# A change to a kernel

A Trainium2 kernel in raw Bass. Each change is traced through the code before it is run; then its result is given, and at the end why.

## The inputs

From the reference program:

~~~python
kernel_name = 'mk_flamingo_gated_d2_seqx_r4_e5d1b3'
~~~

The reference program's inputs, by name, type and shape:

~~~text
x: float32 [8, 100, 256]
ctx_768: float32 [8, 361, 192]
g_xattn: float32 [2]
g_ffn: float32 [2]
L0_xattn_Wq: float32 [256, 256]
L0_xattn_bq: float32 [256]
L0_xattn_Wk: float32 [192, 256]
L0_xattn_bk: float32 [256]
L0_xattn_Wv: float32 [192, 256]
L0_xattn_bv: float32 [256]
L0_xattn_W1: float32 [256, 512]
L0_xattn_b1: float32 [512]
L0_xattn_W2: float32 [512, 256]
L0_xattn_b2: float32 [256]
L0_ffn_w_router: float32 [256, 8]
L0_ffn_w1: float32 [8, 256, 1024]
L0_ffn_b1: float32 [8, 1024]
L0_ffn_w2: float32 [8, 1024, 256]
L0_ffn_b2: float32 [8, 256]
L1_xattn_W_d2v: float32 [256, 192]
L1_xattn_b_d2v: float32 [256]
L1_xattn_W_img: float32 [256, 256]
L1_xattn_b_img: float32 [256]
L1_xattn_W_txt: float32 [256, 256]
L1_xattn_b_txt: float32 [256]
L1_xattn_W_att0: float32 [128, 256]
L1_xattn_b_att0: float32 [128]
L1_xattn_W_att1: float32 [128, 256]
L1_xattn_b_att1: float32 [128]
L1_xattn_W_f1: float32 [1024, 512]
L1_xattn_b_f1: float32 [1024]
L1_xattn_W_f2: float32 [256, 1024]
L1_xattn_b_f2: float32 [256]
L1_ffn_sim_matrix: float32 [256, 16]
L1_ffn_gates: float32 [16]
L1_ffn_q_proj: float32 [16, 256, 128]
L1_ffn_k_proj: float32 [16, 256, 128]
L1_ffn_v_proj: float32 [16, 256, 128]
L1_ffn_o_proj: float32 [16, 128, 256]
~~~

## The kernel

This version passes the check below. Parts that the changes do not touch are left out, as marked.

~~~python
from contextlib import ExitStack
import concourse.bass as bass
import numpy as np
from concourse import mybir
ALU = mybir.AluOpType
ACT = mybir.ActivationFunctionType
AX = mybir.AxisListType
F32 = mybir.dt.float32
BF16 = mybir.dt.bfloat16
I32 = mybir.dt.int32
U32 = mybir.dt.uint32
RMAX = bass.bass_isa.ReduceOp.max
RADD = bass.bass_isa.ReduceOp.add
P = 128
B, N, D = 8, 100, 256
T = B * N
HT = T // 2
M, DT = 361, 192
KC = DT // 2
H, HD = 16, 16
CH = [(0, 121), (121, 121), (242, 119)]
CW = 121
F0 = 512
E0, FE = 8, 1024
KF = FE // P
SLOTS = P
OVER = T // SLOTS
TILES = E0 + OVER
E1, HE = 16, 128
BIT_F = 1024
STAGE = 14004
VW = HD + 1
EXTRA = [[(0, j) for j in range(0, 6)], [(0, j) for j in range(6, 12)], [(0, j) for j in range(12, 16)], [], [],
         [(1, j) for j in range(0, 6)], [(1, j) for j in range(6, 12)], [(1, j) for j in range(12, 16)]]
OWN = (0, 3, 6)
MAGIC = 12582912.0
EPS = 1e-5
BIG = 1e30
CONST = {}
# ... lines 40 to 44 left out
CONST_W = _at
COLS = {"bq": 0, "bk": 2, "b1": 4, "d2v": 8, "img": 10, "att": 12, "txt": 14, "f1": 16, "bv": 24}
COLS_W = 28
ROWS = {"bv": (0, 256), "b2": (256, 512), "att": (512, 768), "f2": (768, 1024),
        "gates": (1024, 1040), "gx": (1040, 1042), "gf": (1042, 1044)}
ROWS_W = 1044
TERN = {}
# ... lines 52 to 56 left out
TERN_W = _at
TERN_NAMES = list(TERN)
CTX_PART = (0, 1, 2, 2, 3, 3, 4, 4)
CTX_PARTS = ((0, 1), (1, 2), (2, 4), (4, 6), (6, 8))
RAW = {"f1": 0}
_at = 5776
for _name in ("f2", "txt", "att0", "att1", "d2v", "img"):
    RAW[_name] = _at
    _at += TERN[_name][1]
FIRST = [0]
UNIT, CHAIN = {}, {}
for _n in range(B):
    _y = FIRST[-1] + 1
    for _u in range(12):
        UNIT[_n, _u] = _y
        _y += 1
        if _u % 2 == 1 and _u // 2 < len(EXTRA[_n]):
            CHAIN[EXTRA[_n][_u // 2]] = _y
            _y += 1
    FIRST.append(_y)
def shape_constants():
    c = np.zeros((P, CONST_W), np.float32)
    def put(name, value):
        a, b = CONST[name]
        c[:, a:b][:value.shape[0]] = value
    i = np.arange(P)
    put("ident", np.eye(P, dtype=np.float32))
    put("ones", np.ones((P, P), np.float32))
    put("before", (i[:N, None] < i[None, :N]).astype(np.float32))
    put("quadmask", (i[:, None] % 64 // HD == i[None, :4]).astype(np.float32))
    put("rowmask", np.stack([i % 64 < 3, (i % 64 >= 32) & (i % 64 < 35)], 1).astype(np.float32))
    e = np.arange(E0)
    put("lower", np.tile((e[None, :] < e[:, None]).astype(np.float32).reshape(1, -1), (P, 1)))
    put("bounds", np.tile(np.arange(1, OVER + 1, dtype=np.float32) * SLOTS, (P, 1)))
    put("base", np.tile(e.astype(np.float32) * SLOTS, (P, 1)))
    put("rev8", np.tile((E0 - e).astype(np.float32), (P, 1)))
    put("rev16", np.tile((E1 - np.arange(E1)).astype(np.float32), (P, 1)))
    put("over", np.tile(np.arange(OVER, dtype=np.float32), (P, 1)))
    return c
def flamingo(nc, d):
    ctx = ExitStack()
    with ctx:
        def sb(name, shape, dt=F32):
            return ctx.enter_context(nc.sbuf_tensor(name, shape, dt))
        def sem(name):
            return ctx.enter_context(nc.semaphore(name))
# ... lines 103 to 111 left out
        wabs = sb("wabs", [P, 14])
        scol = sb("scol", [P, 64])
        kvT = sb("kvT", [P, 2, B, M])
        kvt_region = sb("kvt", [P, 3 * B * 2 * P])
        kvt = kvt_region[0:CW, :].rearrange("p (c b a n) -> p c b a n", c=3, b=B, a=2)
        avg = sb("avg", [P, 2, B])
        w_a = sb("w_a", [P, 1552])
        stats = sb("stats", [N, B, 6])
        tile_expert = sb("tile_expert", [1, OVER], I32)
        slot_of = sb("slot_of", [N, B], U32)
        region = sb("region", [P, 11552])
        stage = sb("stage", [P, STAGE])
        banks = ctx.enter_context(nc.psum_tensor("bank", [P, 8, 512], F32))
        psum = [banks[:, i, :] for i in range(8)]
        def const(name, n=P):
            a, b = CONST[name]
            return consts[0:n, a:b]
        ident = const("ident")
        def raw(name):
            p, w, _ = TERN[name]
            home = stage if name == "f1" else region
            return home[0:p, RAW[name]:RAW[name] + w]
        def weight(name):
            p, w, at = TERN[name]
            return tern[0:p, at:at + w]
# ... lines 137 to 150 left out
        def cut(n):
            at[0] += n
            return stage[:, at[0] - n:at[0]]
# ... lines 154 to 189 left out
        def cut_r(n):
            at_r[0] += n
            return region[:, at_r[0] - n:at_r[0]]
# ... lines 193 to 236 left out
        S = {n: sem(n) for n in (
# ... lines 238 to 246 left out
            "txt_mm", "txt_out", "fsum_done", "bs_mm", "bmax", "bexp", "bnorm", "bturned", "bturn_out",
            "bpv_mm", "f_done", "f1_mm", "f1_out", "q1_done", "f2_mm", "h1_scale", "h1_scaled", "x3_done",
            "sq_done", "simsq_done", "simn_mm", "lg_mm", "lg_act", "lg_vec", "w_done", "wT_mm", "wT_out",
            "wT_stored", "w0_mm", "p_in0", "p_in1", "wb_in0", "wb_in1", "xw_done", "qkv_mm", "qkv_out",
            "vt_mm", "vt_out", "ls_mm", "lmax", "lexp", "lnorm", "lturned", "lturn_out", "lpv_mm", "o_ready",
            "o_in0", "o_in1", "wz_in0", "wz_in1", "z_done", "out_mm", "yT_out", "y_turned", "x4_done",
            "out_stored", "dve_step", "act_step", "gates_done", "unit_max", "thresholds", "pool_step", "below_done", "large_in", "large_abs", "zero_tile_set", "f2_abs",
            "w_kv_in", "ctx_mm", "ctx_out", "v_ones", "f2_in", "qm_done", "x_mm", "x_max", "nm_done", "y_mm_a", "y_out_a", "zo_out",
            "t_mm", "on_done", "f_mm", "txt_ready", "consts_bf", "w1_small_in")}
        block = ctx.enter_context(nc.Block())
        def add_out(dve, a, b):
            dve.wait_ge(S["bpv_mm"], B * a + b + 1)
            dst = fT[:, :, b * N:(b + 1) * N]
            dve.scalar_tensor_tensor(dst, psum[5 + b % 2][:, None, 0:N].to_broadcast([P, 2, N]), 0.1, dst,
                                     ALU.mult, ALU.add).then_inc(S["f_done"], 1)
        @block.sync
        def _(sp):
            def load_context(part):
                b0, b1 = CTX_PARTS[part]
                sp.dma_start(ctx_a[0:KC, :, b0:b1], d["ctxT"][:, :, b0:b1]).then_inc(S[f"ctx_in{part}"], 16)
# ... lines 267 to 282 left out
            for k in range(2):
                sp.dma_start(cols[:, 24 + k:25 + k], d["rows"][0, k * P:(k + 1) * P, None]).then_inc(S["small_in"], 16)
            sp.dma_start(raw("f1"), d["t_f1"]).then_inc(S["large_in"], 16)
            sp.dma_start(w_1[0], d["w_1"][:, 0]).then_inc(S["ffn_in"], 16)
            sp.wait_ge(S["ctx_mm"], 5 * B)
# ... lines 288 to 290 left out
            def load_expert(u, e):
                sp.dma_start(e_w1[u], d["e_w1"][e]).then_inc(S[f"w1_in{u}"], 16)
            def load_expert_2(u, e):
                sp.dma_start(e_w2[u], d["e_w2"][e]).then_inc(S[f"w2_in{u}"], 16)
            def load_bias(u, e):
                sp.dma_start(e_b1[u], d["e_b1"][e]).then_inc(S[f"w2_in{u}"], 16)
                sp.dma_start(e_b2[u], d["e_b2"][bass.ds(e, 1), :].to_broadcast([P, D])).then_inc(S[f"w2_in{u}"], 16)
# ... lines 298 to 304 left out
            def reload(u, t, e):
                sp.wait_ge(S["h_mm"], t * 2 - 2)
                load_expert(u, e)
                sp.wait_ge(S["y_mm"], t - 1)
                load_expert_2(u, e)
                sp.wait_ge(S["y_out"], t + 1)
                load_bias(u, e)
# ... lines 312 to 319 left out
            def load_weights(u, e):
                sp.dma_start(w_bc[u], d["w_dram"][bass.ds(e, 1), :].to_broadcast([P, T])).then_inc(S[f"wb_in{u}"], 16)
            def load_proj(u, e):
                sp.dma_start(p_w[u], d["p_qkv"][e]).then_inc(S[f"p_in{u}"], 16)
# ... lines 324 to 336 left out
            def load_out(u, e):
                sp.dma_start(w_bc[u], d["w_dram"][bass.ds(e, 1), :].to_broadcast([P, T])).then_inc(S[f"wz_in{u}"], 16)
            def load_out_w(u, e):
                sp.dma_start(o_w[u], d["p_o"][e]).then_inc(S[f"o_in{u}"], 16)
# ... lines 341 to 350 left out
            for b in range(B):
                sp.wait_ge(S["x4_done"], b + 1)
                sp.dma_start(d["out"][b], x[:, b, :]).then_inc(S["out_stored"], 16)
            sp.wait_ge(S["out_stored"], 16 * B)
        @block.gpsimd
        def _(pool):
            def reduce_all(n, col, op):
                pool.wait_ge(S["max_part"], n)
                pool.partition_all_reduce(scol[:, col + 1:col + 2], scol[:, col:col + 1], P, op)\
                    .then_inc(S["max_all"], 1)
            pool.memset(zero_tile[:, :], 0.0).then_inc(S["zero_tile_set"], 1)
            reduce_all(1, 0, RMAX)
            pool.wait_ge(S["w_abs"], 1)
            pool.partition_all_reduce(wabs[:, 7:12], wabs[:, 0:5], P, RADD).then_inc(S["w_abs_all"], 1)
            def below(name):
                i, p = TERN_NAMES.index(name), TERN[name][0]
                return pool.tensor_scalar(weight(name), raw(name), ws[0:p, 1, i:i + 1], None, ALU.is_lt)
            def spread_q(b):
                if b == 2:
                    pool.wait_ge(S["ctx_mm"], 5 * B)
                if b >= 3:
                    pool.wait_ge(S["y_mm_a"], FIRST[b - 2])
                pool.tensor_tensor(qm[b % 3], qT[:, :, None, b * N:(b + 1) * N].to_broadcast([P, 2, 4, N]),
                                   const("quadmask")[:, None, :, None].to_broadcast([P, 2, 4, N]),
                                   ALU.mult).then_inc(S["qm_done"], 1)
            pool.wait_ge(S["q_out"], 4)
            pool.wait_ge(S["consts_in"], 16)
            spread_q(0)
            pool.wait_ge(S["w_abs"], 2)
            pool.partition_all_reduce(wabs[:, 13:14], wabs[:, 6:7], P, RADD).then_inc(S["w_abs_all"], 1)
            i, p = TERN_NAMES.index("txt"), TERN["txt"][0]
            pool.wait_ge(S["thresholds"], 1)
            below("txt").then_inc(S["pool_step"], 1)
            pool.wait_ge(S["pool_step"], 1)
            pool.tensor_scalar(raw("txt"), raw("txt"), wabs[0:p, i:i + 1], None, ALU.is_gt).then_inc(S["pool_step"], 1)
            pool.wait_ge(S["pool_step"], 2)
            pool.tensor_tensor(weight("txt"), raw("txt"), weight("txt"), ALU.subtract).then_inc(S["txt_ready"], 1)
            spread_q(1)
            spread_q(2)
            for b in range(3, 6):
                spread_q(b)
            reduce_all(2, 4, RMAX)
            pool.wait_ge(S["w_abs"], 3)
            pool.partition_all_reduce(wabs[:, 12:13], wabs[:, 5:6], P, RADD).then_inc(S["w_abs_all"], 1)
            for b in range(6, B):
                spread_q(b)
            reduce_all(3, 8, RMAX)
            pool.wait_ge(S["zero_tile_set"], 1)
            for t in range(TILES + 2):
                pool.dma_start(d["x_slots"][t * SLOTS:(t + 1) * SLOTS, :], zero_tile[:, :])\
                    .then_inc(S["zeroed"], 16)
# ... lines 402 to 407 left out
            def load_tile(u, t):
                pool.dma_start(xs[u], d["x_slots"][bass.ds(t * SLOTS, SLOTS), :]).then_inc(S[f"xs_in{u}"], 16)
# ... lines 410 to 426 left out
        def _(dve):
            steps = [0]
            def link(ins):
                steps[0] += 1
                ins.then_inc(S["dve_step"], 1)
                dve.wait_ge(S["dve_step"], steps[0])
            def token_stats(b):
                return dve.bn_stats(stats[:, b, :], x[:, b, :])
            def layernorm(k, last_stats):
                link(last_stats)
                for b in range(B):
                    ins = dve.bn_aggr(mv[:, b, :], stats[:, b, :])
                link(ins)
                dve.tensor_scalar(var[:, :], mv[:, :, 1], EPS, None, ALU.add).then_inc(S["ln_var"], 1)
                dve.wait_ge(S["ln_std"], k)
                link(dve.reciprocal(rstd[:, :], std[:, :]))
                for b in range(B):
                    dve.tensor_scalar(xn[:, b, :], x[:, b, :], mv[:, b, 0:1], rstd[:, b:b + 1],
                                      ALU.subtract, ALU.mult).then_inc(S["ln_out"], 1)
            def scale_of(n, col, w):
                dve.wait_ge(S["max_all"], n)
                link(dve.tensor_scalar(scol[:, col + 2:col + 3], scol[:, col + 1:col + 2], 1e-8, 1.0 / 127.0,
                                       ALU.max, ALU.mult))
                link(dve.reciprocal(scol[:, col + 3:col + 4], scol[:, col + 2:col + 3]))
                a = TERN_NAMES.index(w[0])
                link(dve.tensor_scalar(scol[:, 40 + a:40 + a + len(w)], ws[:, 0, a:a + len(w)],
                                       scol[:, col + 2:col + 3], None, ALU.mult))
            def quantise(out, src, tmp, col, p=P):
                link(dve.tensor_scalar(tmp, src, scol[0:p, col + 3:col + 4], MAGIC, ALU.mult, ALU.add))
                return dve.tensor_scalar(out, tmp, MAGIC, None, ALU.subtract)
# ... lines 457 to 463 left out
            def ctx_maximum(part):
                b0, b1 = CTX_PARTS[part]
                dve.wait_ge(S[f"ctx_in{part}"], 16)
                return dve.tensor_reduce(umax[0:KC, part:part + 1], ctx_a[0:KC, :, b0:b1], AX.XYZ, ALU.max,
                                         apply_absolute_value=True)
# ... lines 469 to 475 left out
            link(ins)
            dve.tensor_reduce(scol[0:KC, 0:1], umax[0:KC, 0:5], AX.X, ALU.max).then_inc(S["max_part"], 1)
            dve.wait_ge(S["raw_in"], 16 * 5)
            for i, name in enumerate(TERN_NAMES[:5]):
                p = TERN[name][0]
                ins = dve.tensor_reduce(wabs[0:p, i:i + 1], raw(name), AX.X, ALU.add,
                                        apply_absolute_value=True)
            ins.then_inc(S["w_abs"], 1)
            def thresholds(a, b):
                for i, name in list(enumerate(TERN_NAMES))[a:b]:
                    p, w, _ = TERN[name]
                    ins = dve.tensor_scalar(ws[:, 0, i:i + 1], wabs[:, 7 + i:8 + i], 1.0 / (p * w), 1e-5,
                                            ALU.mult, ALU.max)
                link(ins)
                dve.tensor_scalar(ws[:, 1, a:b], ws[:, 0, a:b], -0.5, None, ALU.mult)
                link(dve.tensor_scalar(wabs[:, a:b], ws[:, 0, a:b], 0.5, None, ALU.mult))
            dve.wait_ge(S["w_abs_all"], 1)
            thresholds(0, 5)
            dve.sem_inc(S["thresholds"], 1)
            def above(name):
                i, p = TERN_NAMES.index(name), TERN[name][0]
                dve.scalar_tensor_tensor(weight(name), raw(name), wabs[0:p, i:i + 1],
                                         weight(name), ALU.is_gt, ALU.subtract).then_inc(S["tern_ready"], 1)
            def ternarise(*names):
                for name in names:
                    i, p = TERN_NAMES.index(name), TERN[name][0]
                    link(dve.tensor_scalar(weight(name), raw(name), ws[0:p, 1, i:i + 1], None,
                                           ALU.is_lt))
                    above(name)
            ternarise("d2v", "img", "att0", "att1")
            dve.wait_ge(S["consts_in"], 16)
            dve.tensor_copy(rows_bf[:, :, :], const("rowmask")[:, :, None].to_broadcast([P, 2, CW]))\
                .then_inc(S["consts_bf"], 1)
            dve.tensor_copy(ident_bf[:, :], ident[0:N, 0:N]).then_inc(S["consts_bf"], 1)
            def chain_maximum(layer_n, j):
                b, m = j // 2, j % 2
                dve.wait_ge(S["y_out_a"], CHAIN[layer_n, j] + 1)
                dve.tensor_reduce(umax[:, j:j + 1], ctx_a[:, m, b, :], AX.X, ALU.max, apply_absolute_value=True)\
                    .then_inc(S["unit_max"], 1)
            def chain_scale(layer_n, col):
                dve.wait_ge(S["unit_max"], 16 * (layer_n + 1))
                dve.tensor_reduce(scol[:, col:col + 1], umax[:, :], AX.X, ALU.max).then_inc(S["max_part"], 1)
            def score_maxima(b, w):
                for h in range(2):
                    dve.wait_ge(S["x_mm"], 2 * (4 * b + w) + h + 1)
                    at_h = 4 * (w % 2) + 2 * h + w // 2
                    bank = 2 * h + (4 if b == 0 else 0)
                    dve.tensor_reduce(nmax[:, b % 2, at_h:at_h + 9:8],
                                      banks[0:N, bank:bank + 2, 0:M], AX.X, ALU.max, negate=True)\
                        .then_inc(S["x_max"], 1)
            def split_maxima(b):
                dve.wait_ge(S["x_max"], 8 * (b + 1))
                nm = nmax[:, b % 2, :].rearrange("p (w i) -> p w i", w=4)
                res = nres[:, :].rearrange("p (w i) -> p w i", w=4)
                hi, mid, lo = (nm3[:, b % 2, :, :, z] for z in range(3))
                link(dve.tensor_copy(hi, nm))
                link(dve.tensor_tensor(res, nm, hi, ALU.subtract))
                link(dve.tensor_copy(mid, res))
                dve.tensor_tensor(lo, res, mid, ALU.subtract).then_inc(S["nm_done"], 1)
            def normalise(b):
                dve.wait_ge(S["t_mm"], b + 1)
                sums = psum[7][0:N, :].rearrange("p (h w) -> p h w", h=H)
                link(dve.reciprocal(recip[:, :], sums[:, :, HD]))
                dve.tensor_tensor(tmp256[:, 0, :].rearrange("p (h w) -> p h w", h=H), sums[:, :, 0:HD],
                                  recip[:, :, None].to_broadcast([N, H, HD]), ALU.mult).then_inc(S["on_done"], 1)
            scale_of(1, 0, ("d2v",))
            quantise(qc[0:KC], ctx_a[0:KC], kvT[0:KC, :, :, :], 0, KC).then_inc(S["quantised"], 1)
            score_maxima(0, 0)
            score_maxima(0, 1)
            dve.wait_ge(S["f2_abs"], 1)
            dve.tensor_tensor(wabs[:, 6:7], scol[:, 52:53], scol[:, 53:54], ALU.add).then_inc(S["w_abs"], 1)
            score_maxima(0, 2)
            dve.wait_ge(S["w_abs_all"], 2)
            thresholds(6, 7)
            ternarise("f2")
            score_maxima(0, 3)
            split_maxima(0)
            for n in range(B + 1):
                for w in range(4):
                    if n + 1 < B:
                        score_maxima(n + 1, w)
                    if w == 0 and n >= 1:
                        for layer_n, j in EXTRA[n - 1][4:]:
                            chain_maximum(layer_n, j)
                        if n == 3:
                            chain_scale(0, 4)
                    if w >= 2 and n < B:
                        for layer_n, j in EXTRA[n][2 * w - 4:2 * w - 2]:
                            chain_maximum(layer_n, j)
                if n + 1 < B:
                    split_maxima(n + 1)
                if n >= 1:
                    normalise(n - 1)
                if n == 3:
                    scale_of(2, 4, ("img",))
                    quantise(qc[:, :, 0:4], ctx_a[:, :, 0:4], ctx_a[:, :, 0:4], 4)
                if n == 4:
                    quantise(qc[:, :, 4:8], ctx_a[:, :, 4:8], ctx_a[:, :, 4:8], 4).then_inc(S["quantised"], 1)
                    dve.wait_ge(S["large_abs"], 4)
                    dve.tensor_reduce(wabs[:, 5:6], scol[:, 48:52], AX.X, ALU.add).then_inc(S["w_abs"], 1)
                if n == 6:
                    dve.wait_ge(S["w_abs_all"], 3)
                    thresholds(5, 6)
            chain_scale(1, 8)
            dve.tensor_scalar(avg[:, :, :], avg[:, :, :], 1.0 / M, None, ALU.mult)
            scale_of(3, 8, ("att0", "att1"))
            quantise(qc, ctx_a, ctx_a, 8).then_inc(S["quantised"], 1)
            dve.wait_ge(S["gates_done"], 1)
            for b in range(B + 1):
                if b < B:
# ... lines 586 to 596 left out
            def over_e(t, n=E0):
                return t[:, :, None].to_broadcast([N, B, n])
            def along_b(row, n=E0):
                return row[:, None, :].to_broadcast([N, B, n])
# ... lines 601 to 701 left out
            dve.tensor_tensor(scol[:, 16:17], umax[:, 0:1], umax[:, 1:2], ALU.max).then_inc(S["max_part"], 1)
# ... lines 703 to 711 left out
            dve.tensor_reduce(scol[:, 20:21], umax[:, :], AX.X, ALU.max).then_inc(S["max_part"], 1)
# ... lines 713 to 749 left out
            def pick(src, out):
                link(dve.tensor_reduce(r_b[:, :], src[:, :, :], AX.X, ALU.max))
                link(dve.tensor_tensor(l_c[:, :, :], src[:, :, :], over_e(r_b, E1), ALU.is_equal))
                link(dve.tensor_tensor(l_c[:, :, :], l_c[:, :, :], along_b(const("rev16", N), E1), ALU.mult))
                link(dve.tensor_reduce(r_b[:, :], l_c[:, :, :], AX.X, ALU.max))
                link(dve.tensor_tensor(out[:, :, :], l_c[:, :, :], over_e(r_b, E1), ALU.is_equal))
# ... lines 756 to 817 left out
        def _(act):
# ... lines 819 to 822 left out
            def layernorm_scale(k):
                act.wait_ge(S["ln_var"], k)
                act.activation(std[:, :], var[:, :], ACT.Sqrt).then_inc(S["ln_std"], 1)
            def layernorm_turn(k):
                for n in range(4):
                    kk, half = n // 2, n % 2
                    act.wait_ge(S["ln_turned"], 4 * (k - 1) + n + 1)
                    act.copy(xT[:, kk, half * HT:(half + 1) * HT], psum[4 + n][:, 0:HT]).then_inc(S["xT_ready"], 1)
            def layernorm(k):
                layernorm_scale(k)
                layernorm_turn(k)
            def context_out(b):
                for m in range(2):
                    act.wait_ge(S["ctx_mm"], 5 * b + m + 1)
                    act.activation(kT[:, m, b, :], psum[(5 * b + m) % 4][:, 0:M], ACT.Identity,
                                   bias=cols[:, 2 + m:3 + m]).then_inc(S["ctx_out"], 1)
                if b == 0:
                    act.wait_ge(S["v_ones"], 1)
                for c, (_, rows_c) in enumerate(CH):
                    act.wait_ge(S["ctx_mm"], 5 * b + c + 3)
                    act.copy(v_b[b][0:rows_c, c, :, 0:HD],
                             psum[(5 * b + 2 + c) % 4][0:rows_c, 0:D].rearrange("p (h w) -> p h w", h=H))\
                        .then_inc(S["ctx_out"], 1)
            act.wait_ge(S["w_kv_in"], 32)
            act.mul(cols[:, 26:28], cols[:, 0:2], 0.25).then_inc(S["act_step"], 1)
            context_out(0)
            context_out(1)
# ... lines 850 to 852 left out
            context_out(3)
            act.wait_ge(S["act_step"], 1)
            for n in range(4):
                m, half = n // 2, n % 2
# ... lines 857 to 859 left out
            for b in range(4, B):
                context_out(b)
                if b == 4:
                    act.wait_ge(S["f2_in"], 16)
                    for part in range(2):
                        at_p = slice(1024 * part, 1024 * part + 1024)
                        ins = act.activation(weight("f2")[:, at_p], raw("f2")[:, at_p], ACT.Abs,
                                             accum_out=scol[:, 52 + part:53 + part])
                    ins.then_inc(S["f2_abs"], 1)
                if b == 5:
                    act.wait_ge(S["small_in"], 16 * 5)
                    act.activation(tg[:, 0:2], rows[:, 1040:1042], ACT.Tanh)
                    act.activation(tg[:, 2:4], rows[:, 1042:1044], ACT.Tanh).then_inc(S["gates_done"], 1)
            def f1_magnitude(part):
                at_p = slice(1024 * part, 1024 * part + 1024)
                if part == 0:
                    act.wait_ge(S["large_in"], 16)
                act.activation(weight("f1")[:, at_p], raw("f1")[:, at_p], ACT.Abs,
                               accum_out=scol[:, 48 + part:49 + part]).then_inc(S["large_abs"], 1)
            def chain_out(layer_n, j):
                y, b, m = CHAIN[layer_n, j], j // 2, j % 2
                if layer_n == 0:
                    summed = {}
                else:
                    summed = {"accum_out": avg[:, m, b:b + 1]}
                bias = COLS["img" if layer_n else "d2v"] + m
                act.wait_ge(S["y_mm_a"], y + 1)
                act.activation(ctx_a[:, m, b, :], psum[4 + y % 3][:, 0:M], ACT.Identity, bias=cols[:, bias:bias + 1],
                               scale=scol[:, 40 + layer_n:41 + layer_n], **summed).then_inc(S["y_out_a"], 1)
            def heads_out(b):
                act.wait_ge(S["f_mm"], b + 1)
                for k in range(2):
                    act.activation(qT[:, k, b * N:(b + 1) * N], psum[7][:, k * N:(k + 1) * N], ACT.Identity,
                                   bias=cols[:, COLS["bv"] + k:COLS["bv"] + k + 1]).then_inc(S["o_out"], 1)
            act.wait_ge(S["quantised"], 1)
            act.wait_ge(S["tern_ready"], 5)
            act.wait_ge(S["txt_ready"], 1)
            for n in range(B + 2):
                if n < B:
                    act.wait_ge(S["y_mm_a"], FIRST[n] + 1)
                    act.copy(nmT[n % 2], psum[4 + FIRST[n] % 3][:, 0:200].bitcast(BF16)).then_inc(S["y_out_a"], 1)
                for u in range(12):
                    if u == 2 and n >= 2:
                        heads_out(n - 2)
                    if u == 10 and 1 <= n <= B:
                        act.wait_ge(S["pv_mm"], n)
                        act.copy(zo, psum[7][:, 0:4 * N]).then_inc(S["zo_out"], 1)
                    if n < B:
                        c, g = u // 4, u % 4
                        rows_c, y = CH[c][1], UNIT[n, u]
                        act.wait_ge(S["y_mm_a"], y + 1)
                        act.activation(probsT[n % 2][0:rows_c, c, g].rearrange("p j n -> p (j n)"),
                                       psum[4 + y % 3][0:rows_c, 0:4 * N], ACT.Exp).then_inc(S["y_out_a"], 1)
                        if u % 2 == 1 and u // 2 < len(EXTRA[n]):
                            chain_out(*EXTRA[n][u // 2])
                        if n == 3 and u % 3 == 2:
                            f1_magnitude(u // 3)
            for n in range(8):
                m, half = n // 2, n % 2
                act.wait_ge(S["h0_mm"], n + 1)
                act.activation(h0T[:, m, half * HT:(half + 1) * HT], psum[4 + n % 4][:, 0:HT], ACT.Relu,
                               bias=cols[:, 4 + m:5 + m]).then_inc(S["h0_out"], 1)
# ... lines 922 to 924 left out
            def turn_tile(u, value):
                act.wait_ge(S["xs_turned"], value)
                act.copy(xsT[u], psum[6 + u][:, 0:D].rearrange("p (k s) -> p k s", k=2)).then_inc(S["xs_out"], 1)
            act.wait_ge(S["quantised"], 3)
            with act.Fori(0, B // 2) as i:
                for u in range(2):
                    for m in range(2):
                        act.wait_ge(S["layer_mm"], i * 4 + (2 * u + m + 1))
                        act.activation(kvT[:, m, i * 2 + u, :], psum[4 + 2 * u + m][:, 0:M], ACT.Identity,
                                       bias=cols[:, COLS["att"] + m:COLS["att"] + m + 1],
                                       scale=scol[:, 43 + m:44 + m]).then_inc(S["layer_out"], 1)
            turn_tile(0, 1)
            with act.Fori(0, TILES // 2) as i:
# ... lines 938 to 949 left out
            for n in range(4):
                m, half = n // 2, n % 2
                act.wait_ge(S["txt_mm"], n + 1)
                act.activation(fT[:, m, half * HT:(half + 1) * HT], psum[n][:, 0:HT], ACT.Identity,
                               bias=cols[:, 14 + m:15 + m], scale=scol[:, 42:43]).then_inc(S["txt_out"], 1)
            for a in range(2):
                for n in range(B + 3):
# ... lines 957 to 1009 left out
        def _(pe):
            pe.sem_inc(S["qkv_mm"], 2)
            pe.sem_inc(S["out_mm"], 2)
            def turn_tokens(k):
                for n in range(4):
                    kk, half = n // 2, n % 2
                    for g in range(4):
                        b = 4 * half + g
                        pe.wait_ge(S["ln_out"], B * (k - 1) + b + 1)
                        ins = pe.transpose(psum[4 + n][:, g * N:(g + 1) * N], xn[:, b, kk * P:(kk + 1) * P],
                                           ident[0:N, 0:N])
                    ins.then_inc(S["ln_turned"], 1)
            def layer(bank, w, src, halves, kk, start=True, stop=True):
                for k in range(kk):
                    ins = pe.matmul(bank, w(k), src(k), start=start and k == 0, stop=stop and k == kk - 1)
                return ins
            def project_context(b):
                pe.wait_ge(S[f"ctx_in{CTX_PART[b]}"], 16)
                for m in range(2):
                    j = 5 * b + m
                    if j >= 4:
                        pe.wait_ge(S["ctx_out"], j - 3)
                    layer(psum[j % 4][:, 0:M], lambda k: w_k[:, k, m * P:(m + 1) * P],
                          lambda k: ctx_a[0:KC, k, b, :], 1, 2).then_inc(S["ctx_mm"], 1)
                for c, (c0, rows_c) in enumerate(CH):
                    j = 5 * b + 2 + c
                    if j >= 4:
                        pe.wait_ge(S["ctx_out"], j - 3)
                    layer(psum[j % 4][0:rows_c, 0:D], lambda k: ctx_a[0:KC, k, b, c0:c0 + rows_c],
                          lambda k: w_v[:, k, :], 1, 2).then_inc(S["ctx_mm"], 1)
# ... lines 1040 to 1068 left out
            def ternary(name, n):
                w = weight(name).rearrange("p (k n) -> p k n", n=n)
                return w
# ... lines 1072 to 1075 left out
            def chain_unit(layer_n, j):
                y, b, m = CHAIN[layer_n, j], j // 2, j % 2
                rows_k = P if layer_n else KC
                w = wi if layer_n else wd
                if j == 0:
                    pe.wait_ge(S["quantised"], layer_n + 1)
                pe.wait_ge(S["y_out_a"], y - 2)
                for k in range(2):
                    ins = pe.matmul(psum[4 + y % 3][:, 0:M], w[:, k, m * P:(m + 1) * P], qc[0:rows_k, k, b, :],
                                    start=k == 0, stop=k == 1)
                ins.then_inc(S["y_mm_a"], 1)
            def score_wave(b, w):
                t, par = w // 2, w % 2
                if w == 0:
                    pe.wait_ge(S["qm_done"], b + 1)
                for i in range(4):
                    if 4 * b + w > 0 and i % 2 == 0:
                        pe.wait_ge(S["x_max"], 2 * (4 * b + w - 1) + i // 2 + 1)
                    at_i = slice(32 * i, 32 * i + 32)
                    ins = pe.matmul(psum[i + (4 if b == 0 else 0)][0:N, 0:M], qm[b % 3][at_i, t, 2 * (i % 2) + par, :], kT[at_i, t, b, :],
                                    start=True, stop=True)
                    if i % 2 == 1:
                        ins.then_inc(S["x_mm"], 1)
            def turn_maxima(b):
                y = FIRST[b]
                if y >= 3:
                    pe.wait_ge(S["y_out_a"], y - 2)
                pe.wait_ge(S["nm_done"], b + 1)
                bank = psum[4 + y % 3][:, 0:200].bitcast(BF16)
                for w in range(4):
                    ins = pe.transpose(bank[:, w * N:(w + 1) * N],
                                       nm3[:, b % 2, w].rearrange("p i z -> p (i z)"), ident_bf[:, :])
                ins.then_inc(S["y_mm_a"], 1)
            def score_pair(b, u):
                c, t = u // 4, u // 2 % 2
                (c0, rows_c), y0 = CH[c], UNIT[b, u]
                bank = [psum[4 + (y0 + g) % 3][0:rows_c, 0:4 * N] for g in range(2)]
                for g in range(2):
                    if y0 + g >= 3:
                        pe.wait_ge(S["y_out_a"], y0 + g - 2)
                    at_g = slice(64 * g, 64 * g + 64)
                    pe.matmul(bank[g], kT[at_g, t, b, c0:c0 + rows_c],
                              qm[b % 3][at_g, t].rearrange("p j n -> p (j n)"), start=True, stop=False)
                if u == 0:
                    pe.wait_ge(S["y_out_a"], FIRST[b] + 1)
                for g in range(2):
                    at_g = slice(64 * g, 64 * g + 64)
                    pe.matmul(bank[g], rows_bf[at_g, t, 0:rows_c], nmT[b % 2][at_g, :],
                              start=False, stop=True).then_inc(S["y_mm_a"], 1)
            def values(b, w):
                t, par = w // 2, w % 2
                if w == 0:
                    pe.wait_ge(S["y_out_a"], FIRST[b + 1])
                    if b >= 1:
                        pe.wait_ge(S["o_out"], 2 * b)
                for c, (_, rows_c) in enumerate(CH):
                    for i in range(4):
                        ins = pe.matmul(psum[7][32 * i:32 * i + VW, w * N:(w + 1) * N],
                                        v_b[b][0:rows_c, c, 8 * t + 2 * i + par, :],
                                        probsT[b % 2][0:rows_c, c, 2 * t + i // 2, 2 * (i % 2) + par, :],
                                        start=c == 0, stop=c == 2)
                if w == 3:
                    ins.then_inc(S["pv_mm"], 1)
            def turn_values(b):
                pe.wait_ge(S["zo_out"], b + 1)
                heads = psum[7][0:N, :].rearrange("p (t i r z) -> p t r i z", t=2, i=4, r=2)
                for w in range(4):
                    ins = pe.transpose(heads[:, w // 2, w % 2], zo[:, w * N:(w + 1) * N], ident)
                ins.then_inc(S["t_mm"], 1)
            def turn_heads(b):
                pe.wait_ge(S["on_done"], b + 1)
                for k in range(2):
                    ins = pe.transpose(psum[7][:, k * N:(k + 1) * N], tmp256[:, 0, k * P:(k + 1) * P],
                                       ident[0:N, 0:N])
                ins.then_inc(S["f_mm"], 1)
            pe.wait_ge(S["q_out"], 4)
            for b in range(4, B):
                project_context(b)
                score_wave(0, b - 4)
            pe.wait_ge(S["ctx_out"], 5 * B)
            pe.wait_ge(S["consts_bf"], 2)
            for n in range(B + 2):
                if n + 1 < B:
                    score_wave(n + 1, 0)
                if n < B:
                    turn_maxima(n)
                for u in range(12):
                    if u == 2:
                        if n >= 2:
                            turn_heads(n - 2)
                        if n + 1 < B:
                            score_wave(n + 1, 1)
                    if u in (4, 6) and n + 1 < B:
                        score_wave(n + 1, u // 2)
                    if u in (4, 8) and 1 <= n <= B:
                        values(n - 1, u // 2 - 2)
                        values(n - 1, u // 2 - 1)
                    if n < B and u % 2 == 0:
                        score_pair(n, u)
                        if u // 2 < len(EXTRA[n]):
                            chain_unit(*EXTRA[n][u // 2])
                if 1 <= n <= B:
                    turn_values(n - 1)
            pe.wait_ge(S["y_out_a"], FIRST[B])
            pe.wait_ge(S["o_out"], 2 * B)
            pe.wait_ge(S["ffn_in"], 32)
            for n in range(8):
                m, half = n // 2, n % 2
# ... lines 1184 to 1205 left out
            pe.matmul(psum[1][0:N, 0:B * E0], const("before", N), oh, start=True, stop=False)
            pe.matmul(psum[1][0:N, 0:B * E0], ones, before, start=False, stop=True).then_inc(S["rank_mm"], 1)
            pe.wait_ge(S["slot_done"], 1)
            last_context_layer()
            pe.wait_ge(S["kv_out"], 6 * (B + 1))
            pe.wait_ge(S["layer_out"], 20)
            def turn_tile(u):
                for k in range(2):
                    ins = pe.transpose(psum[6 + u][:, k * P:(k + 1) * P], xs[u][:, k * P:(k + 1) * P], ident)
                ins.then_inc(S["xs_turned"], 1)
# ... lines 1216 to 1324 left out
            def project(i, u, first, last):
                pe.wait_ge(S[f"p_in{u}"], i * 16 + 16)
                pe.wait_ge(S["xw_done"], i * 2 + (u + 1))
                for j in range(3):
                    for k in range(2):
                        for half in range(2):
                            ins = pe.matmul(psum[2 * j + half][:, 0:HT], p_w[u][:, k, j * HE:(j + 1) * HE],
                                            x_w[u][:, k, half * HT:(half + 1) * HT],
                                            start=first and k == 0, stop=last and k == 1)
                ins.then_inc(S["qkv_mm"], 1)
# ... lines 1335 to 1368 left out
            def project_out(i, u, first, last):
                pe.wait_ge(S[f"o_in{u}"], i * 16 + 16)
                pe.wait_ge(S["z_done"], i * 2 + (u + 1))
                for m in range(2):
                    for half in range(2):
                        ins = pe.matmul(psum[2 * m + half][:, 0:HT], o_w[u][:, m * P:(m + 1) * P],
                                        z_w[u][:, half * HT:(half + 1) * HT], start=first, stop=last)
                ins.then_inc(S["out_mm"], 1)
# ... lines 1377 to 1391 left out
def kernel(x, ctx_768, g_xattn, g_ffn, **w):
    import concourse.bacc as bacc
    from concourse.bass_utils import run_bass_kernel_spmd
    def cut_k(a, p):
        return np.ascontiguousarray(a.reshape(-1, p, a.shape[-1]).swapaxes(0, 1))
# ... lines 1397 to 1437 left out
    dram = {k: nc.dram_tensor("in_" + k, v.shape, mybir.dt.from_np(v.dtype), kind="ExternalInput").ap()
            for k, v in arrays.items()}
    dram["x_slots"] = nc.dram_tensor("x_slots", ((TILES + 2) * SLOTS, D), F32).ap()
    dram["y_slots"] = nc.dram_tensor("y_slots", (TILES * SLOTS, D), F32).ap()
    dram["w_dram"] = nc.dram_tensor("w_dram", (E1, T), F32).ap()
    dram["out"] = nc.dram_tensor("out", (B, N, D), F32, kind="ExternalOutput").ap()
# ... lines 1444 to 1447 left out
~~~

## The check

Each version is built for the chip and then run in the instruction-level simulator with its race detector on. The run must end, and the outputs must be finite and agree with the reference within bounds. A version can fail by a data race, a semaphore race, a deadlock, NaN or inf, wrong values, a read of memory that it has not written, or a refusal by the build. The simulator fills memory that was never written with NaN and refuses most reads of bytes that still belong to an earlier tile. The race detector takes semaphore waits and drains, with what follows from them, as order. Queue order serves between TensorE's matmuls and transposes, except in the row-tile case below; on another engine it does not order a compute instruction's write after an earlier compute instruction's read, whatever the distance. It also counts as data races, when nothing orders them, two engines on one PSUM bank and 32-partition quadrant, reads included; two matmuls from different row tiles of one tiling mode into one bank and quadrant; and two Pool instructions in which different Q7 cores both read or both write the same 16 partitions, the cores being counted from each operand's start partition. A wait on an engine's compute instruction covers its earlier compute instructions. Most reads of SBUF or PSUM bytes last written under another tensor's name are refused, padding included.

## Change 1, to the kernel above

~~~diff
--- before.py
+++ after.py
@@ -64,7 +64,8 @@
     RAW[_name] = _at
     _at += TERN[_name][1]
 FIRST = [0]
-UNIT, CHAIN = {}, {}
+UNIT, CHAIN, TOTAL = {}, {}, {}
+TOP_TURN, TOP_SPREAD, LARGE_SUM = (3, 5), (3, 9), (4, 7)
 for _n in range(B):
     _y = FIRST[-1] + 1
     for _u in range(12):
@@ -72,6 +73,9 @@
         _y += 1
         if _u % 2 == 1 and _u // 2 < len(EXTRA[_n]):
             CHAIN[EXTRA[_n][_u // 2]] = _y
+            _y += 1
+        if (_n, _u) in (TOP_TURN, TOP_SPREAD, LARGE_SUM):
+            TOTAL[_n, _u] = _y
             _y += 1
     FIRST.append(_y)
 def shape_constants():
@@ -117,6 +121,7 @@
         avg = sb("avg", [P, 2, B])
         w_a = sb("w_a", [P, 1552])
         stats = sb("stats", [N, B, 6])
+        top_row = sb("top_row", [1, P])
         tile_expert = sb("tile_expert", [1, OVER], I32)
         slot_of = sb("slot_of", [N, B], U32)
         region = sb("region", [P, 11552])
@@ -250,7 +255,7 @@
             "wT_stored", "w0_mm", "p_in0", "p_in1", "wb_in0", "wb_in1", "xw_done", "qkv_mm", "qkv_out",
             "vt_mm", "vt_out", "ls_mm", "lmax", "lexp", "lnorm", "lturned", "lturn_out", "lpv_mm", "o_ready",
             "o_in0", "o_in1", "wz_in0", "wz_in1", "z_done", "out_mm", "yT_out", "y_turned", "x4_done",
-            "out_stored", "dve_step", "act_step", "gates_done", "unit_max", "thresholds", "pool_step", "below_done", "large_in", "large_abs", "zero_tile_set", "f2_abs",
+            "out_stored", "dve_step", "act_step", "gates_done", "unit_max", "thresholds", "pool_step", "below_done", "large_in", "large_abs", "zero_tile_set", "f2_abs", "sum_mm", "sum_read", "top",
             "w_kv_in", "ctx_mm", "ctx_out", "v_ones", "f2_in", "qm_done", "x_mm", "x_max", "nm_done", "y_mm_a", "y_out_a", "zo_out",
             "t_mm", "on_done", "f_mm", "txt_ready", "consts_bf", "w1_small_in")}
         block = ctx.enter_context(nc.Block())
@@ -376,8 +381,6 @@
             pool.wait_ge(S["q_out"], 4)
             pool.wait_ge(S["consts_in"], 16)
             spread_q(0)
-            pool.wait_ge(S["w_abs"], 2)
-            pool.partition_all_reduce(wabs[:, 13:14], wabs[:, 6:7], P, RADD).then_inc(S["w_abs_all"], 1)
             i, p = TERN_NAMES.index("txt"), TERN["txt"][0]
             pool.wait_ge(S["thresholds"], 1)
             below("txt").then_inc(S["pool_step"], 1)
@@ -387,12 +390,7 @@
             pool.tensor_tensor(weight("txt"), raw("txt"), weight("txt"), ALU.subtract).then_inc(S["txt_ready"], 1)
             spread_q(1)
             spread_q(2)
-            for b in range(3, 6):
-                spread_q(b)
-            reduce_all(2, 4, RMAX)
-            pool.wait_ge(S["w_abs"], 3)
-            pool.partition_all_reduce(wabs[:, 12:13], wabs[:, 5:6], P, RADD).then_inc(S["w_abs_all"], 1)
-            for b in range(6, B):
+            for b in range(3, B):
                 spread_q(b)
             reduce_all(3, 8, RMAX)
             pool.wait_ge(S["zero_tile_set"], 1)
@@ -444,7 +442,8 @@
                     dve.tensor_scalar(xn[:, b, :], x[:, b, :], mv[:, b, 0:1], rstd[:, b:b + 1],
                                       ALU.subtract, ALU.mult).then_inc(S["ln_out"], 1)
             def scale_of(n, col, w):
-                dve.wait_ge(S["max_all"], n)
+                if n != 2:
+                    dve.wait_ge(S["max_all"], n if n == 1 else n - 1)
                 link(dve.tensor_scalar(scol[:, col + 2:col + 3], scol[:, col + 1:col + 2], 1e-8, 1.0 / 127.0,
                                        ALU.max, ALU.mult))
                 link(dve.reciprocal(scol[:, col + 3:col + 4], scol[:, col + 2:col + 3]))
@@ -541,13 +540,13 @@
             scale_of(1, 0, ("d2v",))
             quantise(qc[0:KC], ctx_a[0:KC], kvT[0:KC, :, :, :], 0, KC).then_inc(S["quantised"], 1)
             score_maxima(0, 0)
+            dve.wait_ge(S["sum_mm"], 1)
+            dve.tensor_reduce(wabs[:, 13:14], psum[7][:, 0:2], AX.X, ALU.add).then_inc(S["sum_read"], 1)
             score_maxima(0, 1)
-            dve.wait_ge(S["f2_abs"], 1)
-            dve.tensor_tensor(wabs[:, 6:7], scol[:, 52:53], scol[:, 53:54], ALU.add).then_inc(S["w_abs"], 1)
-            score_maxima(0, 2)
-            dve.wait_ge(S["w_abs_all"], 2)
+            dve.wait_ge(S["sum_read"], 1)
             thresholds(6, 7)
             ternarise("f2")
+            score_maxima(0, 2)
             score_maxima(0, 3)
             split_maxima(0)
             for n in range(B + 1):
@@ -559,6 +558,9 @@
                             chain_maximum(layer_n, j)
                         if n == 3:
                             chain_scale(0, 4)
+                    if n == 3 and w == 2:
+                        dve.wait_ge(S["y_out_a"], TOTAL[TOP_TURN] + 1)
+                        dve.tensor_reduce(scol[0:1, 56:57], top_row[:, :], AX.X, ALU.max).then_inc(S["top"], 1)
                     if w >= 2 and n < B:
                         for layer_n, j in EXTRA[n][2 * w - 4:2 * w - 2]:
                             chain_maximum(layer_n, j)
@@ -567,14 +569,14 @@
                 if n >= 1:
                     normalise(n - 1)
                 if n == 3:
+                    dve.wait_ge(S["y_out_a"], TOTAL[TOP_SPREAD] + 1)
                     scale_of(2, 4, ("img",))
                     quantise(qc[:, :, 0:4], ctx_a[:, :, 0:4], ctx_a[:, :, 0:4], 4)
                 if n == 4:
                     quantise(qc[:, :, 4:8], ctx_a[:, :, 4:8], ctx_a[:, :, 4:8], 4).then_inc(S["quantised"], 1)
-                    dve.wait_ge(S["large_abs"], 4)
-                    dve.tensor_reduce(wabs[:, 5:6], scol[:, 48:52], AX.X, ALU.add).then_inc(S["w_abs"], 1)
-                if n == 6:
-                    dve.wait_ge(S["w_abs_all"], 3)
+                if n == 5:
+                    dve.wait_ge(S["y_out_a"], TOTAL[LARGE_SUM] + 1)
+                    link(dve.tensor_reduce(wabs[:, 12:13], scol[:, 60:64], AX.X, ALU.add))
                     thresholds(5, 6)
             chain_scale(1, 8)
             dve.tensor_scalar(avg[:, :, :], avg[:, :, :], 1.0 / M, None, ALU.mult)
@@ -886,6 +888,17 @@
                 act.wait_ge(S["y_mm_a"], y + 1)
                 act.activation(ctx_a[:, m, b, :], psum[4 + y % 3][:, 0:M], ACT.Identity, bias=cols[:, bias:bias + 1],
                                scale=scol[:, 40 + layer_n:41 + layer_n], **summed).then_inc(S["y_out_a"], 1)
+            def total_out(n, u):
+                y = TOTAL[n, u]
+                bank = psum[4 + y % 3]
+                act.wait_ge(S["y_mm_a"], y + 1)
+                if (n, u) == TOP_TURN:
+                    ins = act.copy(top_row[:, :], bank[0:1, 0:P])
+                elif (n, u) == TOP_SPREAD:
+                    ins = act.copy(scol[:, 5:6], bank[:, 0:1])
+                else:
+                    ins = act.copy(scol[:, 60:64], bank[:, 0:4])
+                ins.then_inc(S["y_out_a"], 1)
             def heads_out(b):
                 act.wait_ge(S["f_mm"], b + 1)
                 for k in range(2):
@@ -912,6 +925,8 @@
                                        psum[4 + y % 3][0:rows_c, 0:4 * N], ACT.Exp).then_inc(S["y_out_a"], 1)
                         if u % 2 == 1 and u // 2 < len(EXTRA[n]):
                             chain_out(*EXTRA[n][u // 2])
+                        if (n, u) in TOTAL:
+                            total_out(n, u)
                         if n == 3 and u % 3 == 2:
                             f1_magnitude(u // 3)
             for n in range(8):
@@ -1084,11 +1099,27 @@
                     ins = pe.matmul(psum[4 + y % 3][:, 0:M], w[:, k, m * P:(m + 1) * P], qc[0:rows_k, k, b, :],
                                     start=k == 0, stop=k == 1)
                 ins.then_inc(S["y_mm_a"], 1)
+            def total_unit(n, u):
+                y = TOTAL[n, u]
+                bank = psum[4 + y % 3]
+                pe.wait_ge(S["y_out_a"], y - 2)
+                if (n, u) == TOP_TURN:
+                    pe.wait_ge(S["max_part"], 2)
+                    ins = pe.transpose(bank[0:1, 0:P], scol[:, 4:5], ident)
+                elif (n, u) == TOP_SPREAD:
+                    pe.wait_ge(S["top"], 1)
+                    ins = pe.matmul(bank[:, 0:1], const("ones")[0:1, :], scol[0:1, 56:57], start=True, stop=True)
+                else:
+                    pe.wait_ge(S["large_abs"], 4)
+                    ins = pe.matmul(bank[:, 0:4], const("ones"), scol[:, 48:52], start=True, stop=True)
+                ins.then_inc(S["y_mm_a"], 1)
             def score_wave(b, w):
                 t, par = w // 2, w % 2
                 if w == 0:
                     pe.wait_ge(S["qm_done"], b + 1)
                 for i in range(4):
+                    if (b, w, i) == (0, 1, 2):
+                        pe.wait_ge(S["sum_read"], 1)
                     if 4 * b + w > 0 and i % 2 == 0:
                         pe.wait_ge(S["x_max"], 2 * (4 * b + w - 1) + i // 2 + 1)
                     at_i = slice(32 * i, 32 * i + 32)
@@ -1151,6 +1182,11 @@
             pe.wait_ge(S["q_out"], 4)
             for b in range(4, B):
                 project_context(b)
+                if b == 5:
+                    pe.wait_ge(S["f2_abs"], 1)
+                    pe.wait_ge(S["x_max"], 2)
+                    pe.matmul(psum[7][:, 0:2], const("ones"), scol[:, 52:54], start=True, stop=True)\
+                        .then_inc(S["sum_mm"], 1)
                 score_wave(0, b - 4)
             pe.wait_ge(S["ctx_out"], 5 * B)
             pe.wait_ge(S["consts_bf"], 2)
@@ -1174,6 +1210,8 @@
                         score_pair(n, u)
                         if u // 2 < len(EXTRA[n]):
                             chain_unit(*EXTRA[n][u // 2])
+                        if (n, u + 1) in TOTAL:
+                            total_unit(n, u + 1)
                 if 1 <= n <= B:
                     turn_values(n - 1)
             pe.wait_ge(S["y_out_a"], FIRST[B])
~~~

### Trace

**Step 1. The hunks.**
- Tables: `TOTAL` adds three y slots, after units (3,5), (3,9), (4,7); later `FIRST`, `UNIT`, `CHAIN` values shift.
- New `top_row` [1,128] fp32; new semaphores `sum_mm`, `sum_read`, `top`.
- Pool: removes `reduce_all(2, 4)`, the two sums into `wabs[:, 13]` and `wabs[:, 12]`, and the waits `w_abs` 2, `w_abs` 3, `max_part` 2.
- `scale_of`: no wait for n=2; `max_all` ≥ n−1 for n≥3.
- DVE: reduces `psum[7][:, 0:2]` into `wabs[:, 13]`; moves `score_maxima(0, 2)`; reduces `top_row` into `scol[0:1, 56]`; reduces `scol[:, 60:64]` into `wabs[:, 12]` at n=5.
- ACT: `total_out` copies into `top_row`, `scol[:, 5:6]`, `scol[:, 60:64]`.
- PE: `total_unit`; a `sum_read` wait in `score_wave(0,1)`; a ones matmul into `psum[7][:, 0:2]` at b=5.

**Step 2. y numbering.** Each n has 1 turn, 12 units and its chains. FIRST = 0, 19, 38, 55 up to n=3.
- n=3: units 0–5 take 56–61, TOP_TURN 62, units 6–9 take 63–66, TOP_SPREAD 67, units 10–11 take 68–69. FIRST[4]=70.
- n=4: units 0–7 take 71–78, LARGE_SUM 79, FIRST[5]=84.
- Banks 4+y%3: 62→6, 67→5, 79→5.
- PE issues `total_unit(n, u+1)` after `score_pair(n, u)`, ACT issues `total_out` after unit u odd. EXTRA[3] and EXTRA[4] are empty, so both streams increment in y order.
- Each `total_unit` waits `y_out_a ≥ y−2`, the evacuation of y−3, which held the same bank.

**Step 3. `max_all` and `w_abs`.** Pool now increments `max_all` at `reduce_all(1)` (→1) and `reduce_all(3)` (→2). `scale_of(3)` waits 2, which matches. `max_part` is still incremented by `chain_scale(0,4)` (→2) and `chain_scale(1,8)` (→3), so `reduce_all(3)` is unchanged. The later `reduce_all` and `scale_of` calls are left out; a call through `scale_of` gets the n−1 shift. `w_abs` and `w_abs_all` keep one increment and one printed wait each.

**Step 4. The sum matmul into bank 7: earlier users.**
- Does it collide with DVE's read of banks 6:8 in `score_maxima(0,0)`, h=1? PE waits `x_max ≥ 2`, the increment of that read.
- `score_wave(0,0)` i=3 wrote bank 7 from a 32-row tile (partitions 96–127), and the sum uses the full array. These are different tiling modes, and `x_max ≥ 2` follows `x_mm ≥ 2`, that matmul's completion.
- Operand `scol[:, 52:54]` is written by the two Abs activations, and `f2_abs` sits on the second. `ones` is ordered through `qm_done ≥ 1`, which follows Pool's `consts_in` wait.

**Step 5. Bank 7: later users.** DVE waits `sum_mm ≥ 1` and reads columns 0:2. `score_wave(0,1)` writes banks 4, 5 (i=0,1), then waits `sum_read ≥ 1` at i=2, before banks 6 and 7. That wait orders the i=3 write after the read. ACT in this phase reads `psum[j % 4]`, banks 0–3, in `context_out`; the q evacuation is partly left out but precedes `q_out ≥ 4`.

**Step 6. Early deadlock?** PE at b=5 needs `f2_abs`. ACT issues it after `context_out(4)`, which needs only `project_context(4)`. PE also needs `x_max ≥ 2`; DVE needs `x_mm` 1, 2 from wave 0, already issued. DVE then waits `sum_mm`, which now has both inputs. DVE's `score_maxima(0,1)` needs `x_mm` 3, 4, and 4 needs `sum_read`, issued before it. `score_wave(0,3)` needs `x_max` 5, 6, now behind `ternarise("f2")`, which contains only `link` waits. No cycle forms.

**Step 7. `thresholds(6,7)` and f2.** It reads `wabs[:, 13]` after `dve.wait_ge(sum_read, 1)`. It writes `wabs[:, 6]`, which nothing printed accesses earlier now. `ternarise("f2")` overwrites `weight("f2")`, written by ACT's Abs. The removed `f2_abs` wait on DVE is replaced by the chain `f2_abs` → PE → `sum_mm` → DVE, which also carries `f2_in`. Value: a ones matmul gives each partition the column sums, and the reduce adds the two, the same total as before up to fp32 summation order.

**Step 8. TOP_TURN (y=62).** The transpose takes `scol[:, 4:5]` [128,1] into `bank[0:1, 0:128]` with a 128×128 identity; operands are fp32 in SBUF and the output is PSUM. `max_part ≥ 2` comes from DVE at n=3, w=0.
- It needs `score_maxima(4,0)` (wave issued at PE n=3 start), `normalise(1)` earlier (`t_mm` 2, end of PE n=2), and chains (0,14), (0,15), evacuated in n=2. All precede y=62.
- ACT writes `top_row` whole and increments to 63; DVE reads it after `y_out_a ≥ 63`.
- DVE reaches that wait after `score_maxima(4,2)`, whose wave PE issues at u=4, before `score_pair(3,4)` and y=62.
- PE's `score_wave(4,3)` at u=6 needs `x_max` of wave 2, issued before DVE's wait, so nothing blocks.

**Step 9. TOP_SPREAD (y=67).** The matmul uses `ones[0:1, :]` (K=1, M=128) with `scol[0:1, 56:57]`, both starting at partition 0.
- Is it a row-tile conflict? Bank 5's previous writer (y=64) is covered by `y_out_a ≥ 65`; the next writer is y=70, `turn_maxima(4)`, which waits `y_out_a ≥ 68`. The neighbouring pairs write banks 4 and 6.
- `top` comes from DVE at w=2, needing only y=62's copy.
- DVE waits `y_out_a ≥ 68` after `score_maxima(4,3)`, `split_maxima(4)` and `normalise(2)`. `normalise(2)` needs `t_mm ≥ 3` from `turn_values(2)` at the end of PE n=3. On its way PE needs only `top`, ACT counts and `o_out` 4, none behind `normalise(2)`.
- `scol[:, 5]` then holds the global maximum in every partition, times 1.0, as `reduce_all(2,4,RMAX)` gave. `scale_of(2)` reads it after the wait on 68.

**Step 10. LARGE_SUM (y=79).** `large_abs` reaches 4 at ACT n=3, u=11, before y=79. The matmul reads `scol[:, 48:52]`, ACT copies into `scol[:, 60:64]`, within the 64 columns. DVE at n=5 waits `y_out_a ≥ 80`, reduces into `wabs[:, 12]` under `link`, and `thresholds(5,6)` reads `wabs[:, 7+5]`. The printed scol columns in use are 0–23, 40–53; columns 56 and 60–63 have no other printed user, and the left-out lines are not guessed at.

**Step 11. Waits lost with removed blocks.** `thresholds(5,6)` writes `wabs[:, 5]`, whose Pool reader is gone. The later rewrite of `weight("f1")` on DVE, in left-out lines, is ordered after ACT's Abs through `y_out_a ≥ 80`. On Pool, `spread_q(3..7)` waits `y_mm_a ≥ FIRST[b−2]`, computed from the new table; `spread_q(6)` waits 70, `spread_q(7)` 84, and PE needs them at n=5 and n=6. `chain_scale(0,4)` reads `umax` before `chain_maximum(1,0)` rewrites it at n=5; `y_out_a ≥ 63` follows `max_part ≥ 2`, so that write is ordered.

**Step 12. Weighing.** No step found an unordered access, a wait cycle or a changed value. The riskiest new access is the full-array matmul into `psum[7][:, 0:2]` between two score waves. It is closed before by `pe.wait_ge(S["x_max"], 2)` and after by `pe.wait_ge(S["sum_read"], 1)`. Residual risk lies in the later `max_all` waits, which are left out, and in the one-row operands at build. The forecast is a pass.

Verdict before the run: it passes the check (chance of passing: 77 in 100).

### Result

The version passed the check.

## Why change 1 passed

A near version failed with a data race:

~~~text
PsumBankConflict: PSUM bank conflict (core 0): Activation READ(bank) and the earlier PE WRITE(bank) both use PSUM bank 3, partitions 0-31, and nothing orders them: the earlier instruction is PE instruction #89 and engine Activation is only synchronized with PE instructions through #84.
Prior Instruction I-2664 :  PE Matmult wait:S[f2_abs]>=1 out=[dt.float32@bank_set+1984:[[4096, 128], [1, 2]]] in=[dt.float32@scol_set+52:[[64, 128], [1, 2]], dt.float32@consts_set+128:[[470, 128], [1, 128]]] start_tensor_calc=True stop_tensor_calc=True tile_size=(128, 128) tile_position=(0, 0)  update:S[sum_mm]++1
[cut]
~~~

From that version to this one (the hunks that bear on the fault; 12 others are left out):

~~~diff
--- before.py
+++ after.py
@@ -535,7 +541,8 @@
             quantise(qc[0:KC], ctx_a[0:KC], kvT[0:KC, :, :, :], 0, KC).then_inc(S["quantised"], 1)
             score_maxima(0, 0)
+            dve.wait_ge(S["sum_mm"], 1)
+            dve.tensor_reduce(wabs[:, 13:14], psum[7][:, 0:2], AX.X, ALU.add).then_inc(S["sum_read"], 1)
             score_maxima(0, 1)
-            dve.wait_ge(S["sum_mm"], 1)
-            link(dve.tensor_reduce(wabs[:, 13:14], psum[3][:, 448:450], AX.X, ALU.add))
+            dve.wait_ge(S["sum_read"], 1)
             thresholds(6, 7)
             ternarise("f2")
@@ -1084,4 +1119,6 @@
                     pe.wait_ge(S["qm_done"], b + 1)
                 for i in range(4):
+                    if (b, w, i) == (0, 1, 2):
+                        pe.wait_ge(S["sum_read"], 1)
                     if 4 * b + w > 0 and i % 2 == 0:
                         pe.wait_ge(S["x_max"], 2 * (4 * b + w - 1) + i // 2 + 1)
@@ -1143,16 +1180,12 @@
                                        ident[0:N, 0:N])
                 ins.then_inc(S["f_mm"], 1)
-            def add_magnitudes(n, parts, col):
-                if n == 1:
-                    pe.wait_ge(S["f2_abs"], 1)
-                else:
-                    pe.wait_ge(S["large_abs"], parts)
-                pe.matmul(psum[3][:, 448:448 + parts], const("ones"), scol[:, col:col + parts],
-                          start=True, stop=True).then_inc(S["sum_mm"], 1)
             pe.wait_ge(S["q_out"], 4)
             for b in range(4, B):
                 project_context(b)
                 if b == 5:
-                    add_magnitudes(1, 2, 52)
+                    pe.wait_ge(S["f2_abs"], 1)
+                    pe.wait_ge(S["x_max"], 2)
+                    pe.matmul(psum[7][:, 0:2], const("ones"), scol[:, 52:54], start=True, stop=True)\
+                        .then_inc(S["sum_mm"], 1)
                 score_wave(0, b - 4)
             pe.wait_ge(S["ctx_out"], 5 * B)
~~~

The change is most exposed at the ones matmul issued at `b == 5`, while `context_out` is still emptying banks 0–3. The near version wrote `psum[3][:, 448:450]` after only `f2_abs`. The message's matmul carries that single wait and writes offset 1984 = 3·512 + 448, in bank 3.

`project_context(5)` fills bank 3 at j = 27, and ACT reads it in `context_out(5)` after `ctx_mm` ≥ 28. The message's numbers fit that read: the four matmuls of j = 28 and j = 29 lie between PE #84 and the sum matmul, #89. That wait covers PE only through j = 27, not the later sum matmul. The columns differ (0:256 against 448:450), but the message counts bank and quadrant. The Trainium skill's page "PSUM — Partial Sum Buffer" states the same: two engines on one bank and 32-partition quadrant collide even at different addresses, with an error and wrong reads on trn2.

This version writes `psum[7][:, 0:2]`, a bank `context_out` never reads. `pe.wait_ge(S["x_max"], 2)` puts it after DVE's read of banks 6 and 7 in `score_maxima(0, 0)`. `pe.wait_ge(S["sum_read"], 1)` at `(0, 1, 2)` holds the next write of bank 7 until DVE has read the sums.

The three later results sit in the y rotation, where `pe.wait_ge(S["y_out_a"], y - 2)` frees each bank. The near version's `add_magnitudes` also aimed the `large_abs` sum at bank 3; its placement of the other two is not printed, and no message shows whether those conflict.

The trace in hindsight. The forecast was right. Steps 4 and 5 decided it, with the `x_max` ≥ 2 and `sum_read` ≥ 1 waits around bank 7; the y values 62, 67, 79 recount correctly. Step 10's "in use are 0–23, 40–53" overstates: 12–15, 17–19, 21–23 and 45–47 have no printed use. Step 9's "needs only `top`, ACT counts and `o_out` 4" omits the `max_part` ≥ 2 wait of TOP_TURN and the `x_max` waits of `score_wave(4, 3)`; DVE issues those increments before `normalise(2)`, so its conclusion stands. Steps 3, 5, 10 and 11 rested on left-out lines (later `max_all` waits, the q evacuation, other `scol` users, the f1 rewrite). The pass settles those for the check, and shows that the build accepts the one-row operands.

To carry over. When a small cross-partition sum moves onto TensorE and needs a PSUM spot, list every engine that touches that bank and quadrant in the same phase, not just those columns, and find one wait before the write and one after the read.
